# A change to a kernel

A Trainium2 kernel in raw Bass. Each change is traced through the code before it is run; then its result is given, and at the end why.

## The inputs

From the reference program:

~~~python
kernel_name = 'mk_conv_preact_d2_conv_nhwc512_r4_a4fb91'
~~~

The reference program's inputs, by name, type and shape:

~~~text
x: float32 [8, 56, 56, 128]
L0_conv_W_u: float32 [256, 128]
L0_conv_b_u: float32 [256]
L0_conv_W_v: float32 [256, 128]
L0_conv_b_v: float32 [256]
L0_conv_W_o: float32 [128, 256]
L0_conv_b_o: float32 [128]
L0_conv_rpe_in_w: float32 [128, 2]
L0_conv_rpe_in_b: float32 [128]
L0_conv_rpe_h_w: float32 [3, 128, 128]
L0_conv_rpe_h_b: float32 [3, 128]
L0_conv_rpe_out_w: float32 [256, 128]
L0_conv_rpe_out_b: float32 [256]
L1_conv_Wq: float32 [128, 128]
L1_conv_Wk: float32 [128, 128]
L1_conv_Wv: float32 [128, 128]
L1_conv_conv_w: float32 [128, 128, 1, 1]
L1_conv_proj_w: float32 [128, 128]
L1_conv_proj_b: float32 [128]
~~~

## The kernel

This version passes the check below. Parts that the changes do not touch are left out, as marked.

~~~python
from contextlib import ExitStack
import concourse.bass as bass
from concourse import mybir
BATCH, SIDE, CH = 8, 56, 128
TOK = SIDE * SIDE
EXP = 2 * CH
GROUP_CH = 4
TAPS = 2 * SIDE - 1
NFFT = 2 * SIDE
NF = NFFT // 2 + 1
HEADS, HD = 8, 16
TT = 112
TPC = 4
COLS = TT * TPC
NCH = TOK // COLS
RC = 4 * TAPS
NRC = TAPS * NFFT // RC
CC = 8
NCC = EXP // CC
RPI = TOK // HEADS // 2
NL = 16
RTOT = BATCH * RPI
RG = 112
NG = RTOT // RG
HALF = RPI // 2
# ... lines 26 to 28 left out
AX = mybir.AxisListType.X
def bcast(ap, axis, n):
    shape = list(ap.shape)
    shape.insert(axis, n)
    return ap.unsqueeze(axis).to_broadcast(shape)
class Net:
    pass
def scratch(nc, t):
    def dram(name, shape):
        return nc.dram_tensor(name, shape, F32, kind="Internal").ap()
    t.U = dram("gate_u", (BATCH, EXP, TOK))
    t.V = dram("conv_in", (BATCH, EXP, TOK))
    t.S = dram("shortcut", (BATCH, CH, TOK))
    t.G = dram("taps", (EXP, TAPS, NFFT))
# ... lines 43 to 49 stand in the diff
    with ExitStack() as ctx:
        raw = ctx.enter_context(nc.sbuf_tensor("w_raw", [128, WEIGHT_TILES, 128], F32))
        ps = [ctx.enter_context(nc.psum_tensor(f"w_ps{n}", [128, 512], F32)) for n in range(4)]
        loaded = ctx.enter_context(nc.semaphore("w_loaded"))
        turned = ctx.enter_context(nc.semaphore("w_turned"))
        copied = ctx.enter_context(nc.semaphore("w_copied"))
        filled = ctx.enter_context(nc.semaphore("w_filled"))
        consts = ctx.enter_context(nc.semaphore("consts_loaded"))
        block = ctx.enter_context(nc.Block())
        rows = [
            (WU, 2, t.L0_conv_W_u.rearrange("(a p) c -> p a c", p=128)),
            (WV, 2, t.L0_conv_W_v.rearrange("(a p) c -> p a c", p=128)),
            (WO, 2, t.L0_conv_W_o.rearrange("p (a c) -> p a c", a=2)),
            (RH, 3, t.L0_conv_rpe_h_w.rearrange("a p c -> p a c")),
            (RO, 2, t.L0_conv_rpe_out_w.rearrange("(a p) c -> p a c", p=128)),
            (WQ, 1, t.L1_conv_Wq), (WK, 1, t.L1_conv_Wk), (WVV, 1, t.L1_conv_Wv),
# ... lines 66 to 74 left out
        consts_in = [(k.ident[:], t.c_ident), (k.avg[:], t.c_avg), (k.fwd_h[:], t.c_fwd_h),
# ... lines 76 to 79 left out
                     (k.proj_b[:], t.L1_conv_proj_b.rearrange("(a o) -> a o", a=1).to_broadcast([128, CH]))]
        @block.sync
        def _(sp):
            for at, n, src in rows:
                dst = raw[:, at:at + n, :] if n > 1 else raw[:, at, :]
                sp.dma_start(dst, src).then_inc(loaded, 16)
        @block.scalar
        def _(act):
            for at, n, src in biases:
                act.dma_start(k.bias[:, at:at + n], src, allow_slow_non_contiguous=True).then_inc(consts, 16)
            for dst, src in consts_in:
                act.dma_start(dst, src, allow_slow_non_contiguous=True).then_inc(consts, 16)
            act.wait_ge(consts, 16 * (len(biases) + len(consts_in)))
            act.wait_ge(loaded, 16 * len(rows))
        @block.vector
        def _(dve):
            dve.memset(k.ones[:], 1.0).then_inc(filled, 1)
            dve.wait_ge(filled, 1)
            for n in range(4):
                lo, hi = 4 * n, min(4 * n + 4, WEIGHT_TILES)
                dve.wait_ge(turned, n + 1)
                dve.tensor_copy(k.w[:, lo:hi, :],
                                ps[n][:, 0:128 * (hi - lo)].rearrange("p (a c) -> p a c", c=128)).then_inc(copied, 1)
            dve.wait_ge(copied, 4)
        @block.tensor
        def _(pe):
            pe.wait_ge(loaded, 16 * len(rows))
            pe.wait_ge(consts, 16 * (len(biases) + len(consts_in)))
            for n in range(4):
                lo, hi = 4 * n, min(4 * n + 4, WEIGHT_TILES)
                for m in range(lo, hi):
                    last = pe.transpose(ps[n][:, 128 * (m - lo):128 * (m - lo) + 128], raw[:, m, :], k.ident[:])
                last.then_inc(turned, 1)
class GroupStats:
    def __init__(self, ctx, nc, name):
        def sb(n, shape):
            return ctx.enter_context(nc.sbuf_tensor(f"{name}_{n}", shape, F32))
        def sem(n):
            return ctx.enter_context(nc.semaphore(f"{name}_{n}"))
        self.parts = sb("bn_parts", [128, NCH, 6])
# ... lines 120 to 125 left out
        self.scale = sb("scale", [128, 1])
        self.shift = sb("shift", [128, 1])
        self.ps = ctx.enter_context(nc.psum_tensor(f"{name}_ps", [128, 512], F32))
        self.s_seen = sem("seen")
        self.s_parts, self.s_mv, self.s_gm_ps, self.s_gm = sem("parts"), sem("mv"), sem("gm_ps"), sem("gm")
# ... lines 131 to 159 left out
def project_in(nc, t, k):
    with ExitStack() as ctx:
        def sb(n, shape):
            return ctx.enter_context(nc.sbuf_tensor(n, shape, F32))
        def psum(n):
            return ctx.enter_context(nc.psum_tensor(n, [128, 512], F32))
        def sem(n):
            return ctx.enter_context(nc.semaphore(n))
        x_in = [sb(f"x_in{n}", [TT, TPC, CH]) for n in range(2)]
# ... lines 169 to 172 left out
        sq = sb("sq", [128, COLS])
# ... lines 174 to 179 left out
        ps_t, ps_ss, ps_bc = psum("ps_turn"), psum("ps_sumsq"), psum("ps_bcast")
# ... lines 181 to 188 left out
        block = ctx.enter_context(nc.Block())
# ... lines 190 to 193 left out
        def _(pool):
            with pool.Fori(0, BATCH // PER) as i:
                for a, c, n in each_chunk():
                    pool.wait_ge(x_turned, i * (PER * NCH) + n + 1)
                    src = t.x_rows[bass.ds((i * PER + a) * TOK + c * COLS, COLS), :]
                    pool.dma_start(x_in[n % 2][:], src.rearrange("(a p) c -> p a c", p=TT)).then_inc(x_loaded[n % 2], 16)
# ... lines 200 to 302 left out
        def sb(n, shape):
            return ctx.enter_context(nc.sbuf_tensor(n, shape, F32))
        def psum(n):
            return ctx.enter_context(nc.psum_tensor(n, [128, 512], F32))
        def sem(n):
            return ctx.enter_context(nc.semaphore(n))
# ... lines 309 to 311 left out
        sq = [sb(f"pos_sq{n}", [128, RC]) for n in range(2)]
# ... lines 313 to 317 left out
        ps_t = [psum(f"ps_pos{n}") for n in range(2)]
# ... lines 319 to 326 left out
        block = ctx.enter_context(nc.Block())
        PAIRS = NRC // 2
        ROUNDS = 4
        @block.gpsimd
        def _(pool):
            with pool.Fori(0, PAIRS) as i:
                for n in range(2):
                    pool.wait_ge(lin, i * 2 + n + 1)
                    pool.dma_start(coords[n][:], t.c_coords[:, bass.ds((i * 2 + n) * RC, RC)]).then_inc(c_loaded[n], 16)
# ... lines 336 to 414 left out
        def _(sp):
            flat = t.G.rearrange("(a p) r q -> p a (r q)", p=128)
            for n in range(2):
                sp.sem_inc(g_stored[n], 16)
            with sp.Fori(0, PAIRS) as i:
                for n in range(2):
                    sp.wait_ge(g_sb, (i * 2 + n) * 2 + 4)
                    sp.dma_start(flat[:, :, bass.ds((i * 2 + n) * RC, RC)], taps[n][:]).then_inc(g_stored[n], 16)
            for n in range(2):
                sp.wait_ge(g_stored[n], 16 * (PAIRS + 1))
def convolve(nc, t, k):
    PC = CC * NF
    with ExitStack() as ctx:
        def sb(n, shape):
            return ctx.enter_context(nc.sbuf_tensor(n, shape, F32))
        def psum(n):
            return ctx.enter_context(nc.psum_tensor(n, [128, 512], F32))
        def sem(n):
            return ctx.enter_context(nc.semaphore(n))
# ... lines 434 to 450 left out
        block = ctx.enter_context(nc.Block())
# ... lines 452 to 463 left out
        def _(pe):
            pe.sem_inc(x_ps, 2)
            pe.sem_inc(g_ps, 1)
            with pe.Fori(0, NCC) as i:
# ... lines 468 to 500 left out
                for n in range(3):
                    for ri in range(2):
                        last = pe.matmul(ps_z[n][0:NFFT, 0:PC], k.tap_q[:, 2 * n + ri, :],
# ... lines 504 to 515 left out
        def _(act):
# ... lines 517 to 534 left out
        def _(dve):
# ... lines 536 to 538 left out
            with dve.Fori(0, NCC) as i:
# ... lines 540 to 544 left out
                for b in range(BATCH):
                    dve.wait_ge(z_ps, i * BATCH + b + 1)
                    for n, z in ((0, 2), (1, 0), (2, 1)):
                        last = dve.tensor_tensor(prod[:, n, :], spec[:, n, :], ps_z[z][0:NFFT, 0:PC], ALU.mult)
# ... lines 549 to 553 left out
        def _(sp):
            for n in range(2):
                sp.sem_inc(y_stored[n], 32)
            with sp.Fori(0, NCC) as i:
                for b in range(BATCH):
                    sp.wait_ge(y_r, i * BATCH + b + 2)
                    for a in range(2):
                        dst = t.Y[b, bass.ds(i * CC, CC), :].rearrange("(c a) (h w) -> a h c w", a=2, w=SIDE)
# ... lines 562 to 564 left out
def project_out(nc, t, k):
    with ExitStack() as ctx:
        def sb(n, shape):
            return ctx.enter_context(nc.sbuf_tensor(n, shape, F32))
        def psum(n):
            return ctx.enter_context(nc.psum_tensor(n, [128, 512], F32))
        def sem(n):
            return ctx.enter_context(nc.semaphore(n))
# ... lines 573 to 577 left out
        xn = sb("xn1", [128, NL, RPI])
        gs = GroupStats(ctx, nc, "gn1")
        ps = [psum(f"ps_wo{n}") for n in range(2)]
        loaded = [sem(f"uys_loaded{n}") for n in range(2)]
        z_ready, o_ps, x1_ready, xn_ready = sem("z_ready"), sem("wo_ps"), sem("x1_ready"), sem("xn_ready")
        x1_stored, xn_stored = sem("x1_stored"), sem("xn_stored")
        block = ctx.enter_context(nc.Block())
        PER = 2
        @block.gpsimd
        def _(pool):
            with pool.Fori(0, BATCH // PER) as i:
                for n in range(PER * NCH):
# ... lines 590 to 592 left out
                    for dst, src in ((u, t.U), (y, t.Y)):
                        pool.dma_start(dst[n % 2][:], src[bass.ds(b, 1)].rearrange("b (a p) t -> p (b a) t", p=128)[:, :, cols])\
                          .then_inc(loaded[n % 2], 16)
                    pool.dma_start(s[n % 2][:], t.S[bass.ds(b, 1)].rearrange("b p t -> (b p) t")[:, cols]).then_inc(loaded[n % 2], 16)
        @block.vector
        def _(dve):
            dve.sem_inc(x1_ready, 2)
            with dve.Fori(0, BATCH // PER) as i:
                for a in range(PER):
# ... lines 602 to 604 left out
                    def gate(c):
                        n = a * NCH + c
                        dve.wait_ge(loaded[n % 2], (i * NCH + n // 2 + 1) * 48)
                        dve.tensor_tensor(z[n % 2][:], u[n % 2][:], y[n % 2][:], ALU.mult).then_inc(z_ready, 1)
                    gate(0)
                    for c in range(NCH):
# ... lines 611 to 613 left out
                        dve.wait_ge(o_ps, b * NCH + c + 1)
                        dve.tensor_tensor(x1[:, c * COLS:(c + 1) * COLS], s[n % 2][:], ps[n % 2][:, 0:COLS], ALU.add).then_inc(x1_ready, 1)
                        dve.wait_ge(x1_ready, b * NCH + c + 3)
                        dve.bn_stats(gs.parts[:, c, :], x1[:, c * COLS:(c + 1) * COLS]).then_inc(gs.s_parts, 1)
                    gs.on_vector(dve, b)
        @block.tensor
        def _(pe):
            with pe.Fori(0, BATCH // PER) as i:
                for a in range(PER):
                    b = i * PER + a
                    for c in range(NCH):
# ... lines 625 to 627 left out
                        for m in range(2):
                            last = pe.matmul(ps[n % 2][:, 0:COLS], k.w[:, WO + m, :], z[n % 2][:, m, :], start=(m == 0), stop=(m == 1))
                        last.then_inc(o_ps, 1)
                    gs.on_tensor(pe, b, k.avg[:])
        @block.scalar
        def _(act):
            act.sem_inc(xn_ready, 4)
            with act.Fori(0, BATCH // PER) as i:
                for a in range(PER):
# ... lines 637 to 640 left out
                    rows = x1[:].rearrange("p (r n) -> p n r", n=NL)
                    for m in range(4):
                        act.activation(xn[:, 4 * m:4 * m + 4, :], rows[:, 4 * m:4 * m + 4, :], ACT.Identity,
                                       bias=gs.shift[:, 0:1], scale=gs.scale[:, 0:1]).then_inc(xn_ready, 1)
        @block.sync
        def _(sp):
            sp.sem_inc(x1_stored, 16)
            sp.sem_inc(xn_stored, 16)
            with sp.Fori(0, BATCH) as b:
                sp.wait_ge(x1_ready, b * NCH + NCH + 2)
                sp.dma_start(t.X1[bass.ds(b, 1)].rearrange("b p t -> (b p) t"), x1[:]).then_inc(x1_stored, 16)
                sp.wait_ge(xn_ready, b * 4 + 8)
                sp.dma_start(t.XN[:, :, bass.ds(b * RPI, RPI)].rearrange("n p r -> p n r"), xn[:]).then_inc(xn_stored, 16)
# ... lines 654 to 659 stand in the diff
        def psum(n):
# ... lines 661 to 855 stand in the diff
            return ctx.enter_context(nc.sbuf_tensor(n, shape, F32))
        def psum(n):
# ... lines 858 to 936 stand in the diff
        k = Net()
        def sb(n, shape):
            return ctx.enter_context(nc.sbuf_tensor(n, shape, F32))
        k.w = sb("weights", [128, WEIGHT_TILES, 128])
        k.bias = sb("biases", [128, 10])
        k.ident, k.avg, k.ones = sb("ident", [128, 128]), sb("group_avg", [128, 128]), sb("ones", [128, 128])
        k.rpe_in = sb("rpe_in", [3, 128])
        k.proj_b = sb("proj_b", [128, CH])
        k.fwd_h, k.fwd_w = sb("fwd_h", [120, NF]), sb("fwd_w", [120, 3, NFFT])
        k.tap_p, k.tap_q = sb("tap_p", [TAPS, 2 * NF]), sb("tap_q", [TAPS, 6, NFFT])
        k.inv_w, k.inv_h = sb("inv_w", [NFFT, 3, NFFT]), sb("inv_h", [2 * NF, 2, 2 * SIDE])
        load_weights(nc, t, k)
# ... lines 949 to 954 left out
def tables():
# ... lines 956 to 975 left out
    cq, sq = np.cos(a), np.sin(a)
    c["c_tap_q"] = np.stack([cq, sq, -sq - cq, cq - sq, cq - sq, cq + sq], axis=1)
# ... lines 978 to 984 left out
    for n, part in enumerate((weight * np.cos(a), -weight * np.sin(a))):
        ih[0:NF, n, 0:SIDE], ih[NF:, n, SIDE:] = part, part
# ... lines 987 to 993 left out
def kernel(**inputs):
# ... lines 995 to 1003 left out
    t.__dict__.update({n[3:]: nc.dram_tensor(n, a.shape, _mybir.dt.from_np(a.dtype), kind="ExternalInput").ap()
# ... lines 1005 to 1007 left out
    t.out_rows = out.rearrange("b h w c -> (b h w) c")
# ... lines 1009 to 1011 left out
~~~

## The check

Each version is built for the chip and then run in the instruction-level simulator with its race detector on. The run must end, and the outputs must be finite and agree with the reference within bounds. A version can fail by a data race, a semaphore race, a deadlock, NaN or inf, wrong values, a read of memory that it has not written, or a refusal by the build. The simulator fills memory that was never written with NaN and refuses most reads of bytes that still belong to an earlier tile.

## Change 1, to the kernel above

~~~diff
--- before.py
+++ after.py
@@ -43,7 +43,7 @@
     t.Y = dram("conv_out", (BATCH, EXP, TOK))
     t.X1 = dram("x_mid", (BATCH, CH, TOK))
     t.XN = dram("x_mid_normed", (NL, CH, RTOT))
-    t.O = dram("heads_out", (RTOT, HD, NL, HEADS))
+    t.O = dram("heads_out", (RTOT, NL // 2, HD * 2 * HEADS))
 WEIGHT_TILES = 15
 WU, WV, WO, RH, RO, WQ, WK, WVV, PW = 0, 2, 4, 6, 9, 11, 12, 13, 14
 def load_weights(nc, t, k):
@@ -654,6 +654,9 @@
             sp.wait_ge(x1_stored, 16 * (BATCH + 1))
             sp.wait_ge(xn_stored, 16 * (BATCH + 1))
 def attend(nc, t, k):
+    STEPS = NG * NL // 2
+    AHEAD = 4
+    D, HH = CH, HEADS * HEADS
     with ExitStack() as ctx:
         def sb(n, shape):
             return ctx.enter_context(nc.sbuf_tensor(n, shape, F32))
@@ -661,195 +664,245 @@
             return ctx.enter_context(nc.psum_tensor(n, [128, 512], F32))
         def sem(n):
             return ctx.enter_context(nc.semaphore(n))
-        def two(n, shape):
-            return [sb(f"{n}{m}", shape) for m in range(2)]
-        D = CH
-        xn = [sb(f"xn_in{m}", [128, 2, RG]) for m in range(2)]
-        sq = two("sq", [RG, 3 * D])
-        v2 = two("v2", [RG, D])
-        norm_sq, norm, norm_c, norm_i = two("norm_sq", [RG, 24]), two("norm", [RG, 24]), two("norm_c", [RG, 24]), two("norm_i", [RG, 24])
-        qk, vh = two("qk", [RG, 2 * D]), two("vh", [RG, D])
-        small = two("small_prod", [RG, HEADS * HEADS * HD])
-        big = two("big_prod", [RG, HEADS * HD * HD])
-        S, S_max, S_sh, A_exp = two("S", [RG, 64]), two("S_max", [RG, 8]), two("S_sh", [RG, 64]), two("A_exp", [RG, 64])
-        A_sum, A_inv, A, B = two("A_sum", [RG, 8]), two("A_inv", [RG, 8]), two("A", [RG, 64]), two("B", [RG, 64])
-        L_max, L_sh, P_exp = two("L_max", [RG, 16]), two("L_sh", [RG, 256]), two("P_exp", [RG, 256])
-        P_sum, P_inv, v_sc = two("P_sum", [RG, 16]), two("P_inv", [RG, 16]), two("v_sc", [RG, D])
-        o_sb = [sb(f"o_sb{m}", [RG, HD, NL, HEADS]) for m in range(2)]
-        ps_qkv = [psum(f"ps_qkv{m}") for m in range(2)]
-        ps_r = [psum(f"ps_sum{m}") for m in range(2)]
-        xn_loaded = [sem(f"xn_loaded{m}") for m in range(2)]
-        names = ("qkv_ps sq_r sqv_r v2_r nsq_r norm_r nc_r ni_r qh_r vh_r sprod_r s_r smax_r ssh_r aexp_r asum_r ainv_r a_r "
-                 "bprod_r b_r mprod_r m_ps lprod_r l_ps lmax_r lsh_r pexp_r psum_r pinv_r vsc_r oprod_r o_ps o_r").split()
+        def bufs(count, n, shape):
+            return [sb(f"{n}{m}", [RG, 2] + shape) for m in range(count)]
+        xn = [sb(f"xn_in{m}", [128, 2, RG]) for m in range(4)]
+        v2, qk, norm_i = bufs(4, "v2_", [D]), bufs(4, "qk_", [2 * D]), bufs(4, "norm_i", [24])
+        sq, norm_sq, norm, norm_c = bufs(2, "sq", [3 * D]), bufs(2, "norm_sq", [24]), bufs(2, "norm", [24]), bufs(2, "norm_c", [24])
+        vh = bufs(2, "vh", [D])
+        small = bufs(1, "small_prod", [HH * HD])[0]
+        S, S_sh, A_exp = bufs(2, "S", [HH]), bufs(2, "S_sh", [HH]), bufs(2, "A_exp", [HH])
+        S_max, A_sum, A_inv = bufs(2, "S_max", [8]), bufs(2, "A_sum", [8]), bufs(2, "A_inv", [8])
+        A, B, Bq, Bqk = bufs(2, "A", [HH]), bufs(2, "B", [HH]), bufs(2, "Bq", [HH]), bufs(2, "Bqk", [HH])
+        m_prod = sb("m_prod", [RG, HEADS, 2, HEADS * HD])
+        l_prod = sb("l_prod", [RG, HEADS, 2, HD * HD])
+        o_prod = sb("o_prod", [RG, HD, 2, HD * HEADS])
+        L_max, L_sh, P_exp = bufs(2, "L_max", [HD]), bufs(2, "L_sh", [HD * HD]), bufs(2, "P_exp", [HD * HD])
+        P_sum, P_inv, v_sc = bufs(2, "P_sum", [HD]), bufs(2, "P_inv", [HD]), bufs(2, "v_sc", [D])
+        o_sb = [sb(f"o_sb{m}", [RG, HD, 2, HEADS]) for m in range(2)]
+        ps_qkv = [psum(f"ps_qkv{j}") for j in range(2)]
+        ps_m = [psum(f"ps_m{m}") for m in range(2)]
+        ps_l = [psum(f"ps_l{m}") for m in range(2)]
+        ps_o = [psum(f"ps_o{m}") for m in range(2)]
+        xn_loaded = [sem(f"xn_loaded{m}") for m in range(4)]
+        names = ("qkv_ps qkv_read nsq norm nc ni vh sprod s smax ssh aexp asum ainv a bprod b bq bqk "
+                 "mprod m_ps lprod l_ps lmax lsh pexp psum pinv vsc oprod o_ps o").split()
         s = {n: sem("at_" + n) for n in names}
-        o_stored = sem("o_stored")
+        o_stored = [sem(f"o_stored{m}") for m in range(2)]
         block = ctx.enter_context(nc.Block())
-        PAIRS = NL // 2
+        def steps(eng, body):
+            for m in range(AHEAD):
+                body(m, m)
+            with eng.Fori(1, STEPS // AHEAD - 1) as i:
+                for m in range(AHEAD):
+                    body(i * AHEAD + m, m)
+            for m in range(AHEAD):
+                body(STEPS - AHEAD + m, m)
+        @block.sync
+        def _(sp):
+            with sp.Fori(0, STEPS // AHEAD) as i:
+                for m in range(AHEAD):
+                    n = i * AHEAD + m
+                    sp.wait_ge(s["qkv_ps"], n * 2 + 2)
+                    src = t.XN[bass.ds(n % (NL // 2) * 2, 2), :, bass.ds(n // (NL // 2) * RG, RG)]
+                    sp.dma_start(xn[m][:], src.rearrange("n p r -> p n r")).then_inc(xn_loaded[m], 16)
+        @block.tensor
+        def _(pe):
+            pe.sem_inc(s["qkv_ps"], 8)
+            pe.sem_inc(s["o_ps"], 1)
+            def qkv(n, m):
+                pe.wait_ge(xn_loaded[m], (n // AHEAD + 1) * 16 if isinstance(n, int) else (n - m) * 4 + 16)
+                for j in range(2):
+                    pe.wait_ge(s["qkv_read"], n * 2 + j + 1)
+                    pe.matmul(ps_qkv[j][0:RG, 0:3 * D], xn[m][:, j, :], k.w[:, WQ:WQ + 3, :].rearrange("p a c -> p (a c)"),
+                              start=True, stop=True).then_inc(s["qkv_ps"], 1)
+            def mixed(n, m):
+                pe.wait_ge(s["mprod"], n + 1)
+                for x in range(HEADS):
+                    last = pe.matmul(ps_m[m % 2][0:RG, 0:2 * D], k.ident[0:RG, 0:RG], m_prod[:, x].rearrange("p j c -> p (j c)"),
+                                     start=(x == 0), stop=(x == HEADS - 1))
+                last.then_inc(s["m_ps"], 1)
+            def outputs(n, m):
+                pe.wait_ge(s["o"], n + 1)
+                pe.wait_ge(s["oprod"], n + 3)
+                for x in range(HD):
+                    last = pe.matmul(ps_o[m % 2][0:RG, 0:2 * D], k.ident[0:RG, 0:RG], o_prod[:, x].rearrange("p j c -> p (j c)"),
+                                     start=(x == 0), stop=(x == HD - 1))
+                last.then_inc(s["o_ps"], 1)
+            def body(n, m):
+                late = isinstance(n, int)
+                for j in range(2):
+                    pe.wait_ge(s["lprod"], n * 2 + j + 1)
+                    for x in range(HEADS):
+                        last = pe.matmul(ps_l[m % 2][0:RG, j * HD * HD:(j + 1) * HD * HD], k.ident[0:RG, 0:RG], l_prod[:, x, j], start=(x == 0), stop=(x == HEADS - 1))
+                last.then_inc(s["l_ps"], 1)
+                if not late or n > 0:
+                    outputs(n - 1, m - 1)
+                if not late or n + 1 < STEPS:
+                    mixed(n + 1, m + 1)
+                if not late or n + 3 < STEPS:
+                    qkv(n + 3, (m + 3) % AHEAD)
+            for n in range(3):
+                qkv(n, n)
+            mixed(0, 0)
+            steps(pe, body)
+            outputs(STEPS - 1, STEPS - 1)
+        @block.scalar
+        def _(act):
+            act.sem_inc(s["qkv_read"], 2)
+            act.sem_inc(s["o"], 2)
+            for m in range(2):
+                act.sem_inc(o_stored[m], 16)
+            def empty(n, m):
+                act.wait_ge(s["vsc"], n + 1)
+                for j in range(2):
+                    act.wait_ge(s["qkv_ps"], n * 2 + j + 9)
+                    act.activation(sq[m % 2][:, j, 0:2 * D], ps_qkv[j][0:RG, 0:2 * D], ACT.Square)
+                    act.activation(sq[m % 2][:, j, 2 * D:], ps_qkv[j][0:RG, 2 * D:3 * D], ACT.Square, scale=2.0)
+                    act.activation(qk[m][:, j], ps_qkv[j][0:RG, 0:2 * D], ACT.Copy)
+                    act.activation(v2[m][:, j], ps_qkv[j][0:RG, 2 * D:3 * D], ACT.Copy, scale=2.0).then_inc(s["qkv_read"], 1)
+            def norms(n, m):
+                act.wait_ge(s["nsq"], n + 1)
+                act.activation(norm[m % 2][:], norm_sq[m % 2][:], ACT.Sqrt).then_inc(s["norm"], 1)
+            def exp1(n, m):
+                act.wait_ge(s["ssh"], n + 1)
+                act.activation(A_exp[m % 2][:], S_sh[m % 2][:], ACT.Exp).then_inc(s["aexp"], 1)
+            def exp2(n, m):
+                act.wait_ge(s["lsh"], n + 1)
+                act.wait_ge(s["oprod"], n + 1)
+                act.activation(P_exp[m % 2][:], L_sh[m % 2][:], ACT.Exp).then_inc(s["pexp"], 1)
+            def leave(n, m):
+                act.wait_ge(s["o_ps"], n + 2)
+                act.wait_ge(o_stored[m % 2], (n // 2 + 1) * 16 if isinstance(n, int) else (n - m % 2) * 8 + 16)
+                act.activation(o_sb[m % 2][:].rearrange("p e j h -> p j e h"),
+                               ps_o[m % 2][0:RG, 0:256].rearrange("p (j e h) -> p j e h", j=2, h=HEADS), ACT.Copy).then_inc(s["o"], 1)
+                act.wait_ge(s["o"], n + 3)
+                dst = t.O[bass.ds(n // (NL // 2) * RG, RG), bass.ds(n % (NL // 2), 1)].rearrange("r n c -> r (n c)")
+                act.dma_start(dst, o_sb[m % 2][:].rearrange("p e j h -> p (e j h)")).then_inc(o_stored[m % 2], 16)
+            def body(n, m):
+                late = isinstance(n, int)
+                if not late or n + 1 < STEPS:
+                    exp1(n + 1, (m + 1) % 4)
+                exp2(n, m)
+                if not late or n + 2 < STEPS:
+                    empty(n + 2, (m + 2) % 4)
+                    norms(n + 2, (m + 2) % 4)
+                leave(n, m)
+            for n in range(2):
+                empty(n, n)
+                norms(n, n)
+            exp1(0, 0)
+            steps(act, body)
+            for m in range(2):
+                act.wait_ge(o_stored[m], 16 * (STEPS // 2 + 1))
+        @block.vector
+        def _(dve):
+            dve.sem_inc(s["vsc"], 4)
+            def heads(ap, g=HEADS):
+                return ap.rearrange("p j (h g) -> p j h g", g=g)
+            def norms(n, m):
+                a, b = m % 2, m % 4
+                dve.wait_ge(s["qkv_read"], n * 2 + 4)
+                dve.tensor_reduce(norm_sq[a][:], heads(sq[a][:], HD), AX, ALU.add).then_inc(s["nsq"], 1)
+                dve.wait_ge(s["norm"], n + 1)
+                dve.tensor_scalar(norm_c[a][:], norm[a][:], 1e-12, None, ALU.max).then_inc(s["nc"], 1)
+                dve.wait_ge(s["nc"], n + 1)
+                dve.reciprocal(norm_i[b][:], norm_c[a][:]).then_inc(s["ni"], 1)
+                dve.wait_ge(s["ni"], n + 1)
+                dve.tensor_tensor(heads(vh[a][:], HD), heads(v2[b][:], HD), bcast(norm_i[b][:, :, 16:24], 3, HD), ALU.mult).then_inc(s["vh"], 1)
+            def scores(n, m):
+                a = m % 2
+                dve.wait_ge(s["vh"], n + 1)
+                for j in range(2):
+                    v = vh[a][:, j].rearrange("p (h d) -> p h d", d=HD)
+                    last = dve.tensor_tensor(small[:, j].rearrange("p (h g d) -> p h g d", h=HEADS, d=HD), bcast(v, 2, HEADS), bcast(v, 1, HEADS),
+                                             ALU.mult)
+                last.then_inc(s["sprod"], 1)
+                dve.wait_ge(s["sprod"], n + 1)
+                dve.tensor_reduce(S[a][:], heads(small[:], HD), AX, ALU.add).then_inc(s["s"], 1)
+                dve.wait_ge(s["s"], n + 1)
+                dve.tensor_reduce(S_max[a][:], heads(S[a][:]), AX, ALU.max).then_inc(s["smax"], 1)
+                dve.wait_ge(s["smax"], n + 1)
+                dve.tensor_tensor(heads(S_sh[a][:]), heads(S[a][:]), bcast(S_max[a][:], 3, HEADS), ALU.subtract).then_inc(s["ssh"], 1)
+            def mix(n, m):
+                a, b = m % 2, m % 4
+                dve.wait_ge(s["aexp"], n + 1)
+                dve.tensor_reduce(A_sum[a][:], heads(A_exp[a][:]), AX, ALU.add).then_inc(s["asum"], 1)
+                dve.wait_ge(s["asum"], n + 1)
+                dve.reciprocal(A_inv[a][:], A_sum[a][:]).then_inc(s["ainv"], 1)
+                dve.wait_ge(s["ainv"], n + 1)
+                dve.tensor_tensor(heads(A[a][:]), heads(A_exp[a][:]), bcast(A_inv[a][:], 3, HEADS), ALU.mult).then_inc(s["a"], 1)
+                dve.wait_ge(s["a"], n + 1)
+                for j in range(2):
+                    x = A[a][:, j].rearrange("p (h g) -> p g h", g=HEADS)
+                    last = dve.tensor_tensor(small[:, j, 0:512].rearrange("p (f g h) -> p f g h", f=HEADS, h=HEADS), bcast(x, 2, HEADS), bcast(x, 1, HEADS),
+                                             ALU.mult)
+                last.then_inc(s["bprod"], 1)
+                dve.wait_ge(s["bprod"], n + 1)
+                dve.tensor_reduce(B[a][:], heads(small[:, :, 0:512]), AX, ALU.add).then_inc(s["b"], 1)
+                dve.wait_ge(s["b"], n + 1)
+                dve.tensor_tensor(heads(Bq[a][:]), heads(B[a][:]), bcast(norm_i[b][:, :, 0:8], 3, HEADS), ALU.mult).then_inc(s["bq"], 1)
+                dve.wait_ge(s["bq"], n + 1)
+                dve.tensor_tensor(heads(Bqk[a][:]), heads(Bq[a][:]), bcast(norm_i[b][:, :, 8:16], 2, HEADS), ALU.mult).then_inc(s["bqk"], 1)
+                dve.wait_ge(s["bqk"], n + 1)
+                for j in range(2):
+                    q = qk[b][:, j, 0:D].rearrange("p (h d) -> p h d", d=HD)
+                    last = dve.tensor_tensor(m_prod[:, :, j].rearrange("p f (g e) -> p f g e", e=HD),
+                                             bcast(Bqk[a][:, j].rearrange("p (f g) -> p f g", f=HEADS), 3, HD), bcast(q, 2, HEADS), ALU.mult)
+                last.then_inc(s["mprod"], 1)
+            def logits(n, m):
+                dve.wait_ge(s["m_ps"], n + 1)
+                for j in range(2):
+                    kk = qk[m % 4][:, j, D:].rearrange("p (h d) -> p h d", d=HD)
+                    mm = ps_m[m % 2][0:RG, j * 128:(j + 1) * 128].rearrange("p (g e) -> p g e", e=HD)
+                    dve.tensor_tensor(l_prod[:, :, j].rearrange("p g (d e) -> p g d e", e=HD), bcast(kk, 3, HD), bcast(mm, 2, HD),
+                                      ALU.mult).then_inc(s["lprod"], 1)
+            def shift(n, m):
+                a = m % 2
+                ll = heads(ps_l[a][0:RG, :].rearrange("p (j c) -> p j c", j=2), HD)
+                dve.wait_ge(s["l_ps"], n + 1)
+                dve.tensor_reduce(L_max[a][:], ll, AX, ALU.max).then_inc(s["lmax"], 1)
+                dve.wait_ge(s["lmax"], n + 1)
+                dve.tensor_tensor(heads(L_sh[a][:], HD), ll, bcast(L_max[a][:], 3, HD), ALU.subtract).then_inc(s["lsh"], 1)
+            def divide(n, m):
+                a, b = m % 2, m % 4
+                dve.wait_ge(s["pexp"], n + 1)
+                dve.tensor_reduce(P_sum[a][:], heads(P_exp[a][:], HD), AX, ALU.add).then_inc(s["psum"], 1)
+                dve.wait_ge(s["psum"], n + 1)
+                dve.reciprocal(P_inv[a][:], P_sum[a][:]).then_inc(s["pinv"], 1)
+                dve.wait_ge(s["pinv"], n + 1)
+                dve.wait_ge(s["oprod"], n + 1)
+                dve.tensor_tensor(v_sc[a][:].rearrange("p j (d h) -> p j d h", h=HEADS), v2[b][:].rearrange("p j (h d) -> p j d h", d=HD),
+                                  bcast(P_inv[a][:], 3, HEADS), ALU.mult).then_inc(s["vsc"], 1)
+            def body(n, m):
+                late = isinstance(n, int)
+                logits(n, m)
+                if not late or n + 1 < STEPS:
+                    scores(n + 1, m + 1)
+                shift(n, m)
+                if not late or n + 1 < STEPS:
+                    mix(n + 1, m + 1)
+                divide(n, m)
+                if not late or n + 2 < STEPS:
+                    norms(n + 2, m + 2)
+            norms(0, 0)
+            norms(1, 1)
+            scores(0, 0)
+            mix(0, 0)
+            steps(dve, body)
         @block.gpsimd
         def _(pool):
-            with pool.Fori(0, NG) as g:
-                with pool.Fori(0, PAIRS // 2) as p:
-                    for m in range(2):
-                        i = g * PAIRS + p * 2 + m
-                        pool.wait_ge(s["qkv_ps"], i * 2 + 2)
-                        pool.dma_start(xn[m][:], t.XN[bass.ds(p * 4 + m * 2, 2), :, bass.ds(g * RG, RG)].rearrange("n p r -> p n r"))\
-                          .then_inc(xn_loaded[m], 16)
-        def pair_loop(eng, body):
-            with eng.Fori(0, NG) as g:
-                with eng.Fori(0, PAIRS // 2) as p:
-                    for m in range(2):
-                        body(g, p, m, (g * PAIRS + p * 2 + m) * 2)
-        @block.tensor
-        def _(pe):
-            pe.sem_inc(s["qkv_ps"], 4)
-            def body(g, p, m, i):
-                pe.wait_ge(xn_loaded[m], g * (PAIRS // 2 * 16) + p * 16 + 16)
+            pool.sem_inc(s["oprod"], 2)
+            def body(n, m):
+                a = m % 2
+                pool.wait_ge(s["vsc"], n + 5)
+                pool.wait_ge(s["o_ps"], n + 1)
                 for j in range(2):
-                    pe.wait_ge(s["qh_r"], i + j + 1)
-                    pe.wait_ge(s["v2_r"], i + j + 1)
-                    pe.matmul(ps_qkv[j][0:RG, 0:3 * D], xn[m][:, j, :], k.w[:, WQ:WQ + 3, :].rearrange("p a c -> p (a c)"),
-                              start=True, stop=True).then_inc(s["qkv_ps"], 1)
-                def summed(j, product, ready, terms, width, done):
-                    pe.wait_ge(s[ready], i + j + 1)
-                    for n in range(terms):
-                        last = pe.matmul(ps_r[j][0:RG, 0:width], k.ident[0:RG, 0:RG], product[:, n * width:(n + 1) * width],
-                                         start=(n == 0), stop=(n == terms - 1))
-                    last.then_inc(s[done], 1)
-                for j in range(2):
-                    pe.wait_ge(s["o_r"], i + j + 1)
-                    summed(j, big[j][:, 0:8 * 128], "mprod_r", HEADS, 128, "m_ps")
-                for j in range(2):
-                    summed(j, big[j][:, :], "lprod_r", HEADS, 256, "l_ps")
-                for j in range(2):
-                    summed(j, big[j][:, :], "oprod_r", HD, 128, "o_ps")
-            pair_loop(pe, body)
-        @block.scalar
-        def _(act):
-            act.sem_inc(s["v2_r"], 2)
-            act.sem_inc(s["o_r"], 2)
-            def body(g, p, m, i):
-                for j in range(2):
-                    act.wait_ge(s["qkv_ps"], i + j + 5)
-                    act.activation(sq[j][:, 0:2 * D], ps_qkv[j][0:RG, 0:2 * D], ACT.Square).then_inc(s["sq_r"], 1)
-                    act.activation(sq[j][:, 2 * D:3 * D], ps_qkv[j][0:RG, 2 * D:3 * D], ACT.Square, scale=2.0).then_inc(s["sqv_r"], 1)
-                    act.activation(v2[j][:], ps_qkv[j][0:RG, 2 * D:3 * D], ACT.Copy, scale=2.0).then_inc(s["v2_r"], 1)
-                for j in range(2):
-                    act.wait_ge(s["nsq_r"], i + j + 1)
-                    act.activation(norm[j][:], norm_sq[j][:], ACT.Sqrt).then_inc(s["norm_r"], 1)
-                for j in range(2):
-                    act.wait_ge(s["ssh_r"], i + j + 1)
-                    act.activation(A_exp[j][:], S_sh[j][:], ACT.Exp).then_inc(s["aexp_r"], 1)
-                for j in range(2):
-                    act.wait_ge(s["lsh_r"], i + j + 1)
-                    act.activation(P_exp[j][:], L_sh[j][:], ACT.Exp).then_inc(s["pexp_r"], 1)
-                act.wait_ge(o_stored, g * 16 + 16)
-                for j in range(2):
-                    act.wait_ge(s["o_ps"], i + j + 1)
-                    act.activation(o_sb[0][:, :, bass.ds(p * 4 + m * 2 + j, 1), :].rearrange("p e n h -> p e (n h)"),
-                                   ps_r[j][0:RG, 0:128].rearrange("p (e h) -> p e h", h=HEADS), ACT.Copy).then_inc(s["o_r"], 1)
-            pair_loop(act, body)
-        @block.vector
-        def _(dve):
-            dve.sem_inc(s["qh_r"], 2)
-            def body(g, p, m, i):
-                both = range(2)
-                def after(j, *waits):
-                    for n in waits:
-                        dve.wait_ge(s[n], i + j + 1)
-                for j in both:
-                    after(j, "sq_r", "sqv_r")
-                    dve.tensor_reduce(norm_sq[j][:], sq[j][:].rearrange("p (a d) -> p a d", d=HD), AX, ALU.add).then_inc(s["nsq_r"], 1)
-                for j in both:
-                    after(j, "norm_r")
-                    dve.tensor_scalar(norm_c[j][:], norm[j][:], 1e-12, None, ALU.max).then_inc(s["nc_r"], 1)
-                for j in both:
-                    after(j, "nc_r")
-                    dve.reciprocal(norm_i[j][:], norm_c[j][:]).then_inc(s["ni_r"], 1)
-                for j in both:
-                    after(j, "ni_r")
-                    dve.wait_ge(s["v2_r"], i + j + 3)
-                    dve.tensor_tensor(vh[j][:].rearrange("p (h d) -> p h d", d=HD), v2[j][:].rearrange("p (h d) -> p h d", d=HD),
-                                      bcast(norm_i[j][:, 16:24], 2, HD), ALU.mult).then_inc(s["vh_r"], 1)
-                    dve.tensor_tensor(qk[j][:].rearrange("p (h d) -> p h d", d=HD),
-                                      ps_qkv[j][0:RG, 0:2 * D].rearrange("p (h d) -> p h d", d=HD),
-                                      bcast(norm_i[j][:, 0:16], 2, HD), ALU.mult).then_inc(s["qh_r"], 1)
-                for j in both:
-                    after(j, "vh_r")
-                    v = vh[j][:].rearrange("p (h d) -> p h d", d=HD)
-                    dve.tensor_tensor(small[j][:].rearrange("p (h g d) -> p h g d", h=HEADS, d=HD), bcast(v, 2, HEADS), bcast(v, 1, HEADS),
-                                      ALU.mult).then_inc(s["sprod_r"], 1)
-                for j in both:
-                    after(j, "sprod_r")
-                    dve.tensor_reduce(S[j][:], small[j][:].rearrange("p (a d) -> p a d", d=HD), AX, ALU.add).then_inc(s["s_r"], 1)
-                for j in both:
-                    after(j, "s_r")
-                    dve.tensor_reduce(S_max[j][:], S[j][:].rearrange("p (h g) -> p h g", g=HEADS), AX, ALU.max).then_inc(s["smax_r"], 1)
-                for j in both:
-                    after(j, "smax_r")
-                    dve.tensor_tensor(S_sh[j][:].rearrange("p (h g) -> p h g", g=HEADS), S[j][:].rearrange("p (h g) -> p h g", g=HEADS),
-                                      bcast(S_max[j][:], 2, HEADS), ALU.subtract).then_inc(s["ssh_r"], 1)
-                for j in both:
-                    after(j, "aexp_r")
-                    dve.tensor_reduce(A_sum[j][:], A_exp[j][:].rearrange("p (h g) -> p h g", g=HEADS), AX, ALU.add).then_inc(s["asum_r"], 1)
-                for j in both:
-                    after(j, "asum_r")
-                    dve.reciprocal(A_inv[j][:], A_sum[j][:]).then_inc(s["ainv_r"], 1)
-                for j in both:
-                    after(j, "ainv_r")
-                    dve.tensor_tensor(A[j][:].rearrange("p (h g) -> p h g", g=HEADS), A_exp[j][:].rearrange("p (h g) -> p h g", g=HEADS),
-                                      bcast(A_inv[j][:], 2, HEADS), ALU.mult).then_inc(s["a_r"], 1)
-                for j in both:
-                    after(j, "a_r")
-                    a = A[j][:].rearrange("p (h g) -> p g h", g=HEADS)
-                    dve.tensor_tensor(small[j][:, 0:512].rearrange("p (g f h) -> p g f h", g=HEADS, h=HEADS), bcast(a, 2, HEADS), bcast(a, 1, HEADS),
-                                      ALU.mult).then_inc(s["bprod_r"], 1)
-                for j in both:
-                    after(j, "bprod_r")
-                    dve.tensor_reduce(B[j][:], small[j][:, 0:512].rearrange("p (a h) -> p a h", h=HEADS), AX, ALU.add).then_inc(s["b_r"], 1)
-                for j in both:
-                    after(j, "b_r")
-                    dve.wait_ge(s["qh_r"], i + j + 3)
-                    q = qk[j][:, 0:D].rearrange("p (h d) -> p h d", d=HD)
-                    dve.tensor_tensor(big[j][:, 0:1024].rearrange("p (f g e) -> p f g e", f=HEADS, e=HD),
-                                      bcast(B[j][:].rearrange("p (f g) -> p f g", f=HEADS), 3, HD), bcast(q, 2, HEADS),
-                                      ALU.mult).then_inc(s["mprod_r"], 1)
-                for j in both:
-                    after(j, "m_ps")
-                    kk = qk[j][:, D:2 * D].rearrange("p (h d) -> p h d", d=HD)
-                    mm = ps_r[j][0:RG, 0:128].rearrange("p (g e) -> p g e", e=HD)
-                    dve.tensor_tensor(big[j][:].rearrange("p (g d e) -> p g d e", g=HEADS, e=HD), bcast(kk, 3, HD), bcast(mm, 2, HD),
-                                      ALU.mult).then_inc(s["lprod_r"], 1)
-                for j in both:
-                    after(j, "l_ps")
-                    dve.tensor_reduce(L_max[j][:], ps_r[j][0:RG, 0:256].rearrange("p (d e) -> p d e", e=HD), AX, ALU.max).then_inc(s["lmax_r"], 1)
-                for j in both:
-                    after(j, "lmax_r")
-                    dve.tensor_tensor(L_sh[j][:].rearrange("p (d e) -> p d e", e=HD), ps_r[j][0:RG, 0:256].rearrange("p (d e) -> p d e", e=HD),
-                                      bcast(L_max[j][:], 2, HD), ALU.subtract).then_inc(s["lsh_r"], 1)
-                for j in both:
-                    after(j, "pexp_r")
-                    dve.tensor_reduce(P_sum[j][:], P_exp[j][:].rearrange("p (d e) -> p d e", e=HD), AX, ALU.add).then_inc(s["psum_r"], 1)
-                for j in both:
-                    after(j, "psum_r")
-                    dve.reciprocal(P_inv[j][:], P_sum[j][:]).then_inc(s["pinv_r"], 1)
-                for j in both:
-                    after(j, "pinv_r")
-                    dve.tensor_tensor(v_sc[j][:].rearrange("p (d h) -> p d h", h=HEADS), v2[j][:].rearrange("p (h d) -> p d h", d=HD),
-                                      bcast(P_inv[j][:], 2, HEADS), ALU.mult).then_inc(s["vsc_r"], 1)
-                for j in both:
-                    after(j, "vsc_r")
-                    dve.tensor_tensor(big[j][:].rearrange("p (d e h) -> p d e h", d=HD, h=HEADS),
-                                      bcast(P_exp[j][:].rearrange("p (d e) -> p d e", e=HD), 3, HEADS),
-                                      bcast(v_sc[j][:].rearrange("p (d h) -> p d h", h=HEADS), 2, HD), ALU.mult).then_inc(s["oprod_r"], 1)
-            pair_loop(dve, body)
-        @block.sync
-        def _(sp):
-            sp.sem_inc(o_stored, 16)
-            with sp.Fori(0, NG) as g:
-                sp.wait_ge(s["o_r"], g * NL + NL + 2)
-                sp.dma_start(t.O[bass.ds(g * RG, RG)].rearrange("r e n h -> r (e n h)"),
-                               o_sb[0][:].rearrange("r e n h -> r (e n h)")).then_inc(o_stored, 16)
-            sp.wait_ge(o_stored, 16 * (NG + 1))
+                    last = pool.tensor_tensor(o_prod[:, :, j].rearrange("p d (e h) -> p d e h", h=HEADS),
+                                              bcast(P_exp[a][:, j].rearrange("p (d e) -> p d e", e=HD), 3, HEADS),
+                                              bcast(v_sc[a][:, j].rearrange("p (d h) -> p d h", h=HEADS), 2, HD), ALU.mult)
+                last.then_inc(s["oprod"], 1)
+            steps(pool, body)
 def project_final(nc, t, k):
     with ExitStack() as ctx:
         def sb(n, shape):
@@ -858,79 +911,92 @@
             return ctx.enter_context(nc.psum_tensor(n, [128, 512], F32))
         def sem(n):
             return ctx.enter_context(nc.semaphore(n))
-        o_in = [sb(f"o_in{n}", [HALF, 2, 2, 128]) for n in range(2)]
-        x_in = [sb(f"x1_in{n}", [128, 2, 2, HALF]) for n in range(2)]
-        oT = [sb(f"oT{n}", [128, 4, HALF]) for n in range(2)]
-        res = [sb(f"res{n}", [HALF, 4, CH]) for n in range(2)]
+        EQ = 4
+        NQ = HD // EQ
+        o_in = [sb(f"o_in{n}", [HALF, NL // 2, HD, 2 * HEADS]) for n in range(2)]
+        o_row = [sb(f"o_row{n}", [HALF, EQ, 128]) for n in range(2)]
+        x_in = [sb(f"x1_in{n}", [128, HD, HALF]) for n in range(2)]
+        oT = [sb(f"oT{n}", [128, EQ, HALF]) for n in range(2)]
+        res = [sb(f"res{n}", [HALF, EQ, CH]) for n in range(2)]
         ps_t = [psum(f"ps_ot{n}") for n in range(2)]
         ps_o = [psum(f"ps_out{n}") for n in range(2)]
         loaded = [sem(f"fin_loaded{n}") for n in range(2)]
-        turned, copied, summed, done = sem("o_turned"), sem("o_copied"), sem("out_ps"), sem("out_ready")
+        rowed, turned, copied, summed, done = sem("o_rowed"), sem("o_turned"), sem("o_copied"), sem("out_ps"), sem("out_ready")
         stored = [sem(f"out_stored{n}") for n in range(2)]
         block = ctx.enter_context(nc.Block())
-        STEPS = BATCH * HD // 2
-        EP = HD // 2
-        def step_loop(eng, body):
-            with eng.Fori(0, BATCH) as b:
-                with eng.Fori(0, EP // 2) as q:
-                    for n in range(2):
-                        body(b, q, n, b * EP + q * 2 + n)
-        @block.gpsimd
-        def _(pool):
-            def body(b, q, n, at):
-                pool.wait_ge(summed, at + 1)
-                for half in range(2):
-                    pool.dma_start(o_in[n][:, half],
-                                 t.O[bass.ds(b * RPI + half * HALF, HALF), bass.ds(q * 4 + n * 2, 2)].rearrange("r e n h -> r e (n h)"))\
-                      .then_inc(loaded[n], 16)
-                pool.dma_start(x_in[n][:].rearrange("p e a r -> p (e a r)"),
-                             t.X1[bass.ds(b, 1)].rearrange("b p t -> (b p) t")[:, bass.ds((q * 2 + n) * 2 * RPI, 2 * RPI)])\
-                  .then_inc(loaded[n], 16)
-            step_loop(pool, body)
+        def parts(b):
+            return [(h, q, q % 2, (b * 2 + h) * NQ + q) for h in range(2) for q in range(NQ)]
+        @block.sync
+        def _(sp):
+            with sp.Fori(0, BATCH) as b:
+                for h in range(2):
+                    sp.wait_ge(summed, (b * 2 + h + 1) * NQ)
+                    sp.dma_start(o_in[h][:].rearrange("r n e c -> r (n e c)"),
+                                 t.O[bass.ds(b * RPI + h * HALF, HALF)].rearrange("r n c -> r (n c)")).then_inc(loaded[h], 16)
+                    src = t.X1[bass.ds(b, 1)].rearrange("b p (e h r) -> h p (b e) r", h=2, r=HALF)
+                    sp.dma_start(x_in[h][:], src[h]).then_inc(loaded[h], 16)
         @block.tensor
         def _(pe):
-            pe.sem_inc(summed, 2)
-            def body(b, q, n, at):
-                pe.wait_ge(loaded[n], b * (EP // 2 * 48) + q * 48 + 48)
-                for e in range(2):
-                    for half in range(2):
-                        m = 2 * e + half
-                        last = pe.transpose(ps_t[n][:, m * HALF:(m + 1) * HALF], o_in[n][:, half, e, :], k.ident[0:HALF, 0:HALF])
+            pe.sem_inc(summed, 2 * NQ)
+            def turn(h, q, n, at):
+                pe.wait_ge(rowed, at + 1)
+                for m in range(EQ):
+                    last = pe.transpose(ps_t[n][:, m * HALF:(m + 1) * HALF], o_row[n][:, m, :], k.ident[0:HALF, 0:HALF])
                 last.then_inc(turned, 1)
+            def project(h, q, n, at):
                 pe.wait_ge(copied, at + 1)
                 pe.wait_ge(done, at + 1)
-                for m in range(4):
+                for m in range(EQ):
                     out = ps_o[n][0:HALF, m * CH:(m + 1) * CH]
                     pe.matmul(out, oT[n][:, m, :], k.w[:, PW, :], start=True, stop=False)
-                    last = pe.matmul(out, x_in[n][:, m // 2, m % 2, :], k.ident[:], start=False, stop=True)
+                    last = pe.matmul(out, x_in[h][:, q * EQ + m, :], k.ident[:], start=False, stop=True)
                 last.then_inc(summed, 1)
-            step_loop(pe, body)
+            with pe.Fori(0, BATCH) as b:
+                todo = parts(b)
+                pe.wait_ge(loaded[0], b * 32 + 32)
+                turn(*todo[0])
+                for p, part in enumerate(todo):
+                    if p + 1 < len(todo):
+                        turn(*todo[p + 1])
+                    if part[0] == 1 and part[1] == 0:
+                        pe.wait_ge(loaded[1], b * 32 + 32)
+                    project(*part)
         @block.scalar
         def _(act):
-            def body(b, q, n, at):
+            for n in range(2):
+                act.sem_inc(stored[n], 16)
+            def row(b, h, q, n, at):
+                act.wait_ge(loaded[h], b * 32 + 32)
+                act.activation(o_row[n][:].rearrange("r e (n c) -> r e n c", c=2 * HEADS),
+                               o_in[h][:, :, q * EQ:(q + 1) * EQ, :].rearrange("r n e c -> r e n c"), ACT.Copy).then_inc(rowed, 1)
+            def copy(h, q, n, at):
                 act.wait_ge(turned, at + 1)
-                act.activation(oT[n][:].rearrange("p a r -> p (a r)"), ps_t[n][:, 0:4 * HALF], ACT.Copy).then_inc(copied, 1)
-            step_loop(act, body)
+                act.activation(oT[n][:].rearrange("p a r -> p (a r)"), ps_t[n][:, 0:EQ * HALF], ACT.Copy).then_inc(copied, 1)
+            def store(b, h, q, n, at):
+                act.wait_ge(done, at + 3)
+                rows = t.out_rows[bass.ds(b * TOK, TOK), :].rearrange("(e h r) c -> h r e c", h=2, r=HALF)
+                act.dma_start(rows[h][:, q * EQ:(q + 1) * EQ, :], res[n][:]).then_inc(stored[n], 16)
+            with act.Fori(0, BATCH) as b:
+                todo = parts(b)
+                row(b, *todo[0])
+                for p, part in enumerate(todo):
+                    if p + 1 < len(todo):
+                        row(b, *todo[p + 1])
+                    copy(*part)
+                    if p:
+                        store(b, *todo[p - 1])
+                store(b, *todo[-1])
+            for n in range(2):
+                act.wait_ge(stored[n], 16 * (BATCH * NQ + 1))
         @block.vector
         def _(dve):
             dve.sem_inc(done, 2)
-            def body(b, q, n, at):
-                dve.wait_ge(summed, at + 3)
-                dve.wait_ge(stored[n], b * (EP // 2 * 16) + q * 16 + 16)
-                dve.tensor_tensor(res[n][:], ps_o[n][0:HALF, :].rearrange("p (a c) -> p a c", a=4),
-                                  bcast(k.proj_b[0:HALF, :], 1, 4), ALU.add).then_inc(done, 1)
-            step_loop(dve, body)
-        @block.sync
-        def _(sp):
-            for n in range(2):
-                sp.sem_inc(stored[n], 16)
-            def body(b, q, n, at):
-                sp.wait_ge(done, at + 3)
-                row = b * TOK + (q * 2 + n) * 2 * RPI
-                sp.dma_start(t.out_rows[bass.ds(row, 2 * RPI), :].rearrange("(a r) c -> r a c", r=HALF), res[n][:]).then_inc(stored[n], 16)
-            step_loop(sp, body)
-            for n in range(2):
-                sp.wait_ge(stored[n], 16 * (STEPS // 2 + 1))
+            with dve.Fori(0, BATCH) as b:
+                for h, q, n, at in parts(b):
+                    dve.wait_ge(summed, at + 1 + 2 * NQ)
+                    dve.wait_ge(stored[n], b * (NQ * 16) + (h * NQ // 2 + q // 2 + 1) * 16)
+                    dve.tensor_tensor(res[n][:], ps_o[n][0:HALF, :].rearrange("p (a c) -> p a c", a=EQ),
+                                      bcast(k.proj_b[0:HALF, :], 1, EQ), ALU.add).then_inc(done, 1)
 def build(nc, t):
     scratch(nc, t)
     with ExitStack() as ctx:
~~~

### Trace

1. Hunks in order.
- `t.O` becomes (1568, 8, 256).
- `attend` gets `STEPS`, `AHEAD`, `HH`.
- The `attend` body is rewritten. `xn`, `v2`, `qk`, `norm_i` get four slots and most others two. `small`, `m_prod`, `l_prod`, `o_prod` get one. There are eight PSUM tensors, new semaphores, loads on sync, the last product on gpsimd, and stores on scalar.
- `project_final` is rewritten. Whole half-images load into `o_in` and `x_in`, scalar gathers `o_row`, and scalar stores.

2. Constants. RPI = 196, RTOT = 1568, NG = 14, so STEPS = 112. `steps` runs n = 0..3, then i = 1..26 (n = 4..107), then 108..111. Slot m equals n % 4 in all three. The sync loop runs 28 × 4 = 112 loads, the same count.

3. Space. The eight `psum` calls fill exactly eight 2 KiB banks, and no outer PSUM tensor is printed in `build`. SBUF per partition: the three products take 8192 + 16384 + 16384, `small` 8192, `qk` 8192, `sq` 6144, `L_sh` and `P_exp` 4096 each, and the rest under 25 KB. That is near 95 KB, far from the limit.

4. Can `xn` be overwritten early? Load n waits `qkv_ps` >= 2n+2. The seed is 8, so n = 3 needs 8 and n = 4 needs 10, which is both matmuls of step 0. PE waits `(n - m) * 4 + 16`. From n = 4, `qkv(7, 3)` gives 32, the second load of slot 3. From n = 5, `qkv(8, 0)` gives 48, the third load of slot 0. Both are right, with one DMA in flight per semaphore.

5. `ps_qkv` and the copies. PE waits `qkv_read` >= 2n+j+1 with seed 2, so step 1, j = 0 needs 3, the first release. Scalar waits 2n+j+9 = seed 8 plus that matmul. Only the fourth activation increments, yet DVE reads all four results. The Trainium skill (PSUM page) calls the ScalarE queue strict FIFO, so the last increment stands behind the earlier three. `empty(4)` waits `vsc` >= 5, seed 4 plus `divide(0)`. That is DVE's last reader of `v2[0]`, after `mix(0)` and `logits(0)` read `qk[0]`. `sq[0]` at n = 2 is behind scalar's own wait for `nsq` 1.

6. DVE's order in step n is logits n, scores n+1, shift n, mix n+1, divide n, norms n+2.
- `small`: scores writes it, and its reduce is awaited by `s`. Then mix writes 0:512, awaited by `b`, before the next scores.
- `m_prod`: `mix(n+1)` follows `logits(n)`, which waited `m_ps` >= n+1.
- `l_prod`: `logits(n)` follows `shift(n-1)`, which waited `l_ps` >= n.
- `vh[a]`: `norms(n+2)` follows `scores(n)`.
- `norm_i` has four slots; `mix(n)` is done before `norms(n+4)`.
- Each same-engine read of a fresh result has its wait: `nc`, `ni`, `vh`, `sprod`, `s`, `smax`, `asum`, `ainv`, `a`, `bprod`, `b`, `bq`, `bqk`, `lmax`, `psum`, `pinv`. The Vector page demands these, since DRAIN does not protect such a read.

7. PSUM sharing. `mixed(n+1)` writes `ps_m[(n+1)%2]` behind `mprod` n+2, which DVE issues after `logits(n)`, hence after the last read by `logits(n-1)`. `ps_l[n%2]` is written behind `lprod(n)`, later than `shift(n-2)`. Its two groups of 256 columns run one after the other, so the second `start` clears only bits of a finished group. `ps_o[n%2]` needs `o` >= n+1, seed 2, so `leave(n-2)`. For m = 0, `m - 1` is -1 and -1 % 2 = 1, the right bank. No bank is read and written together.

8. The gpsimd product. Pool has no PSUM port; its operands `P_exp`, `v_sc`, `o_prod` are all SBUF. It waits `vsc` >= n+5 (seed 4 + n+1). Is `P_exp` covered without a `pexp` wait? `divide(n)` waited `pexp` >= n+1 before incrementing `vsc`, so yes by the chain. `o_ps` >= n+1 with seed 1 means `outputs(n-1)` has finished reading `o_prod`. Reuse of `P_exp[a]` (scalar) and `v_sc[a]` (DVE) waits `oprod` >= n+1: seed 2 plus steps to n-2. These close. Inputs and output share partitions, so the warning about different Q7 cores does not bite.

9. Deadlock? At the start, `empty(0)`, `norms(0)`, `empty(1)`, `norms(1)` release `qkv(2)`, DVE gets to `mix(0)` after `exp1(0)`, then PE gets `mixed(0)`. In the middle, `leave(n)` needs `outputs(n)`, in PE step n+1. That follows `lprod(n+1)`, which needs `m_ps(n+1)` from PE step n, and DVE's `norms(n+2)`, whose `norm` scalar issued just before `leave(n)`. PE's `qkv(n+3)` needs `empty(n+2)`, also before `leave(n)`. `empty(n+2)` needs `divide(n-2)` and matmuls of PE step n-1. No cycle. At the end, n = 111 skips everything ahead, and the final `outputs(111)` serves `leave(111)`.

10. `o_stored` waits: n = 4 gives 48, n = 5 gives (5-1)*8+16 = 48, n = 6 gives 64. Each equals (n//2+1)*16, and the end is 16*57 for 56 stores plus the seed. The store follows `o` >= n+3, so its own activation has completed.

11. Arithmetic. q enters as `bcast(q, 2)`, indexed by f, and its norm is `bcast(..., 3)` on B[f,g], also f. The k norm is on g through axis 2, and k in `logits` is indexed by g. B is symmetric, so the (f g) relabelling is harmless. Squared norms of v use scale 2.0, matching `v2`. `o_prod` sums over d into (j, e, h), as `leave` unpacks it. Tensor operands have at most three free dims.

12. Layout. `t.O` holds (pair, e, j, h), and `o_in` views it as (n, e, c = (j h)). `o_row` gathers r, e, (n c), which is line-major then heads, the old 128-wide row. The token is e·196 + h·98 + r in both the X1 view and the output view, as before.

13. `project_final` counts. Sync waits (2b+h+1)*4 with seed 8: 4, 8, then 12, which means four projects of half 0 are done. `loaded` needs 32 per trip. `row(p+1)` reuses `o_row` of p-1 after `copy(p-1)` saw it turned. `copy(p)` overwrites `oT` of `project(p-2)`, and PE ran that before `turn(p)`; the skill states matmuls complete in order. `turn(p+1)` follows `project(p-1)`, which waited `copied`. DVE waits at+9 and the store slots 16, 16, 32, 32, 48… as q//2 and h advance, four stores per slot per image, ending at 16*33. `done` at+1 frees `ps_o` of at-2, and the store waits at+3. All match.

14. Builder questions. `(b e)` merges a size-1 b whose stride (128·3136) is not that of a dense merge. `%` and `//` on a loop expression feed `bass.ds`. The bytes are well defined in each: n = 9 gives lines 2..3, group 1, rows 112..223. How the builder treats the two forms is not printed, and no finding rests on it.

15. Weighing. No fault was met in hazards, counts, layout or space. The riskiest new access is pool's read of `P_exp`, closed by `vsc` >= n+5 after DVE's `pexp` wait. The remaining risk is a refusal by the build over the forms in step 14. The forecast is a pass.

Verdict before the run: it passes the check (chance of passing: 83 in 100).

### Result

The version passed the check.

## Why change 1 passed

A near version failed with a data race:

~~~text
RaceCondition: Single-core race (core 0)
WRITE(o_in0) without proper synchronization with prior op READ(o_in0) which is Activation instruction #2980, but this WRITE is only synchronized with Activation instructions through #2979. The current op is SDMA packets on HWDGE queue of SP (qSPDynamicHW) engines 0,1,2,3,4,5,6,7,8,9,10,11,12,13 (#801 on engine 0).
Prior Instruction I-5348 : ACT Activation wait:S[fin_loaded0]>=R[Activation_tmp_5333] out=[dt.float32@o_row0_set:[[512, 98], [1, 512]]] in=[dt.float32@o_in0_set+128:[[2048, 98], [16, 4], [256, 8], [1, 16]], 0, 1, 0] func=ActivationFunctionType.Copy  update:S[o_rowed]++1
[cut]
~~~

From that version to this one (the hunks that bear on the fault; 8 others are left out):

~~~diff
--- before.py
+++ after.py
@@ -909,5 +931,5 @@
             with sp.Fori(0, BATCH) as b:
                 for h in range(2):
-                    sp.wait_ge(summed, (b * 2 + h) * NQ + 1)
+                    sp.wait_ge(summed, (b * 2 + h + 1) * NQ)
                     sp.dma_start(o_in[h][:].rearrange("r n e c -> r (n e c)"),
                                  t.O[bass.ds(b * RPI + h * HALF, HALF)].rearrange("r n c -> r (n c)")).then_inc(loaded[h], 16)
~~~

The fragile place is reuse of `o_in[h]` in `project_final`. Scalar's `row` reads it four times per half (q = 0..3) and PE's `project` reads `x_in[h]` four times. One sync DMA each refills them for the next image. `sp.wait_ge(summed, (b * 2 + h + 1) * NQ)` guards both.

`summed` is seeded with 8. For b = 1, h = 0 the wait is 12, so four projects have finished. Each project needs `copied`, hence `turned`, hence `rowed`, so all four reads of `o_in[0]` are complete.

The near version waited `(b * 2 + h) * NQ + 1`, which is 9: one project. PE runs `turn` of part 1 before that project, and scalar runs `row(0)`, `row(1)`, `copy(0)`, then `row(2)`. The chain ends at `copy(0)`. The message fits: the write is ordered through Activation #2979 only, and unordered read #2980 has offset `+128`, which is q = 2 (q × 4 × 16). That #2979 is `copy(0)` is likely. The `x_in` refill had the same short wait; its report was not run.

The rule comes from the code and the message: a refill that one engine issues into a buffer that other engines read, with no barrier between, must wait for the last reader, through a count that implies it. The DMA page of the Trainium skill says a semaphore wait happens on the issuing sequencer before dispatch, so this wait is the guard.

On a chip. No chip run of this version is shown, and a pass in the simulator leaves that open.

The trace in hindsight. The forecast was right. Step 13 decided it: "4, 8, then 12, which means four projects of half 0 are done" is the exact count that the near version lacked. It did not spell out that those projects imply the four `row` reads of `o_in`, and step 15 named pool's `P_exp` read as riskiest instead. Recounted values hold: 112 steps, `qkv_ps` 8 and 10, `xn_loaded` 32 and 48, `o_stored` 48, 48, 64 and 16*57, final `stored` 16*33, and about 95.7 KB of SBUF for the tensors that `attend` itself allocates. Step 3 gave that figure as the whole use per partition, but the tensors that `build` holds in `k` add about 17 KB, so the total is near 113 KB, still far from the limit. The pass settles step 14's doubts: the builder accepts `(b e)` and the `%` and `//` expressions in `bass.ds`. Step 3 left the outer PSUM tensors to printed lines only.

To carry over. When several small loads become one large buffer read in parts, recompute the refill's wait so that it counts the last part's reader, not the first, and follow the chain from that count back to every engine that reads the buffer.
